# A change to a kernel

A Trainium2 kernel in raw Bass. Each change is traced through the code before it is run; then its result is given, and at the end why.

## The inputs

The reference program's inputs, by name, type and shape:

~~~text
x: float32 [16, 256, 128]
ctx_1024: float32 [16, 64, 128]
itok_BxS2_0_99: int32 [16, 64]
mask_1x1xSxS2_if1: int32 [1, 1, 256, 64]
mask_Bx1xSxS2_ff1: float32 [16, 1, 256, 64]
L0_xattn_Wq: float32 [128, 128]
L0_xattn_Wk: float32 [128, 128]
L0_xattn_Wv: float32 [128, 128]
L0_xattn_Wo: float32 [128, 128]
L0_xattn_bo: float32 [128]
L0_ffn_ln_g: float32 [128]
L0_ffn_ln_b: float32 [128]
L0_ffn_aw1: float32 [128, 512]
L0_ffn_ab1: float32 [512]
L0_ffn_aw2: float32 [512, 128]
L0_ffn_ab2: float32 [128]
L0_ffn_gate_w: float32 [128, 6]
L0_ffn_gate_b: float32 [6]
L0_ffn_ew1: float32 [6, 128, 256]
L0_ffn_eb1: float32 [6, 256]
L0_ffn_ew2: float32 [6, 256, 128]
L0_ffn_eb2: float32 [6, 128]
L0_ffn_gens: float32 [4, 128, 128]
L0_ffn_gc_w: float32 [256, 1]
L0_ffn_gc_b: float32 [1]
L1_xattn_Wq: float32 [128, 128]
L1_xattn_bq: float32 [128]
L1_xattn_Wk: float32 [128, 128]
L1_xattn_bk: float32 [128]
L1_xattn_Wv: float32 [128, 128]
L1_xattn_bv: float32 [128]
L1_xattn_Wo: float32 [128, 128]
L1_xattn_bo: float32 [128]
L1_ffn_Wg: float32 [128, 16]
L1_ffn_W1: float32 [16, 128, 256]
L1_ffn_b1: float32 [16, 256]
L1_ffn_W2: float32 [16, 256, 128]
L1_ffn_b2: float32 [16, 128]
L2_xattn_wq: float32 [128, 128]
L2_xattn_bq: float32 [128]
L2_xattn_wk: float32 [128, 128]
L2_xattn_bk: float32 [128]
L2_xattn_wv: float32 [128, 128]
L2_xattn_bv: float32 [128]
L2_xattn_wo: float32 [128, 128]
L2_xattn_bo: float32 [128]
L2_ffn_q_node_w: float32 [15, 128]
L2_ffn_q_node_b: float32 [15]
L2_ffn_q_w1: float32 [16, 128, 64]
L2_ffn_q_b1: float32 [16, 64]
L2_ffn_q_w2: float32 [16, 64, 128]
L2_ffn_q_b2: float32 [16, 128]
L2_ffn_k_node_w: float32 [15, 128]
L2_ffn_k_node_b: float32 [15]
L2_ffn_k_w1: float32 [16, 128, 64]
L2_ffn_k_b1: float32 [16, 64]
L2_ffn_k_w2: float32 [16, 64, 128]
L2_ffn_k_b2: float32 [16, 128]
L2_ffn_v_node_w: float32 [15, 128]
L2_ffn_v_node_b: float32 [15]
L2_ffn_v_w1: float32 [16, 128, 64]
L2_ffn_v_b1: float32 [16, 64]
L2_ffn_v_w2: float32 [16, 64, 128]
L2_ffn_v_b2: float32 [16, 128]
L3_xattn_Wq: float32 [16, 128, 8]
L3_xattn_bq: float32 [16, 8]
L3_xattn_Wk: float32 [16, 128, 8]
L3_xattn_bk: float32 [16, 8]
L3_xattn_Wv: float32 [16, 128, 8]
L3_xattn_bv: float32 [16, 8]
L3_xattn_Wo: float32 [128, 128]
L3_xattn_bo: float32 [128]
L3_ffn_weight_int8: int8 [128, 128]
L3_ffn_weight_scale: float32 [128, 1]
L3_ffn_bias: float32 [128]
~~~

## The kernel

This version passes the check below. Parts that the changes do not touch are left out, as marked.

~~~python
from contextlib import ExitStack
import concourse.bass as bass
from concourse import mybir
F32 = mybir.dt.float32
F32R = mybir.dt.float32r
BF16 = mybir.dt.bfloat16
I32 = mybir.dt.int32
I8 = mybir.dt.int8
ALU = mybir.AluOpType
ACT = mybir.ActivationFunctionType
AX = mybir.AxisListType
P = 128
B, S, SK = 16, 256, 64
T = B * S // P
TB = S // P
H, HD = 16, 8
# ... lines 17 to 22 left out
def need(eng, sem, value):
    if not isinstance(value, int) or value > 0:
        eng.wait_ge(sem, value)
# ... lines 26 to 29 left out
class Chain:
    def __init__(self, eng, sem):
        self.eng, self.sem, self.n = eng, sem, 0
    def __call__(self, ins, base=0):
        self.n += 1
        ins.then_inc(self.sem, 1)
        self.eng.wait_ge(self.sem, base + self.n)
def cols(pack, layout, name):
    lo, hi, rows = layout[name]
# ... lines 39 to 41 left out
        self.nc, self.ctx, self.A, self.lay = nc, ctx, A, layouts
# ... lines 43 to 45 left out
        self.pack = {}
    def sb(self, name, shape, dt=F32):
        return self.ctx.enter_context(self.nc.sbuf_tensor(name, shape, dt))
    def gpsimd_dma_sem(self, name):
        return self.ctx.enter_context(self.nc.semaphore(name))
    def w(self, pack, name):
        lo, hi, rows = self.lay[pack][name]
        return self.pack[pack][0:rows, lo:hi]
class Stage:
    def __init__(self, core, name):
        self.core, self.name, self.nc = core, name, core.nc
# ... lines 57 to 63 left out
    def sb(self, name, shape, dt=F32):
        return self.stack.enter_context(self.nc.sbuf_tensor(f"{self.name}_{name}", shape, dt))
    def ps(self, name, shape, dt=F32):
        return self.stack.enter_context(self.nc.psum_tensor(f"{self.name}_{name}", shape, dt))
    def sem(self, name):
        sem = self.stack.enter_context(self.nc.semaphore(f"{self.name}_{name}"))
        self.used.append(sem.num)
        return sem
# ... lines 72 to 90 left out
    def on_vector(dve):
        dve.tensor_scalar(ve[:], var, EPS, None, ALU.add).then_inc(s_ve, 1)
        dve.wait_ge(s_sd, 1)
        link = Chain(dve, s_own)
        link(dve.reciprocal(out, sd[:]))
        link(dve.tensor_tensor(nt[:], ve[:], out, ALU.mult))
        link(dve.tensor_tensor(nt[:], nt[:], out, ALU.mult))
        link(dve.tensor_scalar(nt[:], nt[:], -0.5, 1.5, ALU.mult, ALU.add))
        link(dve.tensor_tensor(out, out, nt[:], ALU.mult))
# ... lines 100 to 110 left out
    def on_tensor(pe):
        if key_mask:
            pe.wait_ge(s_c, 1)
        for n in range(2):
            ctx = kc[:, 8 * n:8 * n + 8, :] if key_mask else c2[:, 8 * n:8 * n + 8, 0, :]
            for g in range(NQ):
                need(pe, s_l, NQ * n + g - 1)
                pe.matmul(pk[g % 2][0:3 * HR, :], w("wk3")[:, 3 * HR * g:3 * HR * g + 3 * HR], ctx, start=True, stop=True).then_inc(s_k, 1)
        for b in range(B):
            pe.matmul(pv[b // 4][:, P * (b % 4):P * (b % 4) + P], c2[:, b, :, :], w("wv"), start=True, stop=True).then_inc(s_v, 1)
# ... lines 121 to 136 left out
        lo = slice(HR, 2 * HR)
# ... lines 138 to 154 left out
def prep_mha(core, L, key_mask, statistics=False):
# ... lines 156 to 158 left out
        on_tensor, on_scalar, on_vector = prep_parts(core, L, key_mask, st, pk, pv)
        if statistics:
            bn, s_bn = st.sb("bn", [P, T, 6]), st.sem("bn")
# ... lines 162 to 187 left out
def prep_key_mask(core, stack):
    core.keep = stack.enter_context(core.nc.sbuf_tensor("keep", [P, B * SK], F32))
# ... lines 190 to 199 left out
    sb = lambda name, shape, dt=F32: stack.enter_context(core.nc.sbuf_tensor(f"{name}{L}", shape, dt))
    mask.keep, mask.any_word = mask.raw if mask.raw.dtype == F32 else sb("keep", [P, n, SK]), sb("any_word", [1, 1], I32)
def mask_parts(core, L, mask, st, pm):
    lo, lor = st.sb(f"lo{L}", [P, P]), st.sb(f"lor{L}", [1, 1])
    s_m, s_t, s_own = st.sem(f"mask_m{L}"), st.sem(f"mask_t{L}"), st.sem(f"mask_own{L}")
    def on_tensor(pe):
        pe.wait_ge(s_m, 1)
        pe.transpose(pm, lo[:], core.w("ctx", "ident")).then_inc(s_t, 1)
    def on_vector(dve):
        link = Chain(dve, s_own)
        dve.memset(lo[:], 1.0)
        link(dve.tensor_scalar(mask.keep[:], mask.raw[:], 0.0, None, ALU.not_equal))
        dve.tensor_reduce(lo[:, 0:1], mask.keep[:], AX.XY, ALU.min).then_inc(s_m, 1)
        dve.wait_ge(s_t, 1)
        link(dve.tensor_reduce(lor[:], pm[0:1, :], AX.X, ALU.min))
        dve.tensor_scalar(mask.any_word[:], lor[:], -1.0, 1.0, ALU.mult, ALU.add)
    return on_tensor, on_vector
def mha(core, L, mask=None, key_mask=False):
    X, MV, RS = core.X, core.MV, core.RS
    KS, VB = core.KS[L], core.VB[L]
    ident = core.w("ctx", "ident")
# ... lines 221 to 225 left out
    QB, KB, QT = 3, 4, 4
    QS = QT * P
    SC = HD ** -0.5
    with Stage(core, f"mha{L}") as st:
        two = lambda name, shape, dt=F32: [st.sb(f"{name}{u}", shape, dt) for u in range(2)]
        xh = st.sb("xh", [P, QT, P])
# ... lines 232 to 240 left out
            xT, at, aT = st.sb("xT", [P, QS]), st.sb("at", [P, P]), two("aT", [P, P])
# ... lines 242 to 245 left out
        rc, bn = two("rc", [P, CH, 2]), two("bn", [P, 6])
# ... lines 247 to 257 left out
        pY, pN = pYb[:, 0:P], pYb[0:2 * H, P:P + S]
        names = "nb xh bo k xTp xT qp qh q S nm nh nx nTp nT ST G P O OT V rc at aTp aT Y X bn msk zt one zero qw mw".split()
        s = {n: st.sem(n) for n in names}
        s_ld = [st.sem(f"stacked{u}") for u in range(QB)]
        s_m = [st.sem(f"shift{u}") for u in range(2)]
        LD, LM, LW = 16 * 3, 16, 16 * 2
        rs_act, rs_dve = token_scales(core, st, MV[:, :, 1], RS[:], "a")
        blk = st.block()
        live = lambda t: 0 <= t < T
# ... lines 267 to 394 left out
            def x_evac(q):
                act.wait_ge(s["xTp"], q + 1)
                need(act, s["qp"], q)
                act.activation(xT[:], pQ[:], ACT.Copy).then_inc(s["xT"], 1)
# ... lines 399 to 451 left out
        def _(dve):
            def pipeline(masked):
# ... lines 454 to 457 left out
                def largest(t):
                    dve.wait_ge(s["S"], t + 1)
                    if masked:
                        mi = t % TB if mask.shared else t
                        kp = mask.keep[:, mi:mi + 1, :]
                        link(dve.tensor_scalar(fill[:], kp, -mask.fill_value, mask.fill_value, ALU.mult, ALU.add))
                        link(dve.tensor_tensor(pS[:], pS[:], kp.to_broadcast([P, H, SK]), ALU.mult))
                        link(dve.tensor_tensor(pS[:], pS[:], fill[:].to_broadcast([P, H, SK]), ALU.add))
                    dve.tensor_reduce(nm[:, t, :], pS[:], AX.X, ALU.max, negate=True).then_inc(s["nm"], 1)
                def split_shift(b):
                    dve.wait_ge(s["nm"], TB * b + 2)
                    need(dve, s["nTp"], b - 1)
                    src = nm[:, TB * b:TB * b + TB, :].rearrange("p v (g h) -> p v g h", h=NH)
# ... lines 471 to 473 left out
                def masked_T(b, i):
                    dve.wait_ge(s["ST"], TB * b + i + 1)
                    for v in range(TB):
                        mi = v if mask.shared else TB * b + v
                        kp = mask.keep[:, mi:mi + 1, :]
# ... lines 479 to 483 left out
                        for m in range(4):
                            for j in range(4):
                                cols = slice(P * v + 32 * m, P * v + 32 * m + 32)
                                dve.tensor_copy(WF[32 * j:32 * j + 32, :, cols], WT[32 * m:32 * m + 32, :, j, :])
                                ins = dve.tensor_copy(KF[32 * j:32 * j + 32, cols], kT[32 * m:32 * m + 32, 32 * (j % 2):32 * (j % 2) + 32])
                        link(ins)
# ... lines 490 to 497 stand in the diff
                        dve.reciprocal(rc[r % 2][:], pVc[:, :, 2 * HD:VW]).then_inc(s["rc"], 1)
                    if even(t) and live(t - 2):
                        split_shift((t - 2) // TB)
                    if live(t - HT):
                        need(dve, s["aTp"], r)
                        dve.wait_ge(s["rc"], r + 1)
                        dve.tensor_tensor(at[:].rearrange("p (c h d) -> p c h d", h=2, d=HD),
                                          pVc[:, :, 0:2 * HD].rearrange("p c (h d) -> p c h d", d=HD),
                                          rc[r % 2][:].unsqueeze(3).to_broadcast([P, CH, 2, HD]), ALU.mult).then_inc(s["at"], 1)
                    if live(t - HT - 1):
                        x = t - HT - 1
# ... lines 509 to 514 stand in the diff
                    if masked and live(t - UN):
                        masked_T((t - UN) // TB, (t - UN) % TB)
                    if t % QT == 2 and live(t + 6):
                        q_low(quad(t + 6))
                    if live(t - HT - 1):
                        dve.wait_ge(s["bn"], x + 1)
# ... lines 521 to 547 left out
def live(b):
    return not isinstance(b, int) or 0 <= b < B
MARK = -3e38
def prep_top(core):
    w = lambda n: core.w("top", n)
    with Stage(core, "ptop") as st:
# ... lines 554 to 569 left out
        def _(act):
            for n in range(2):
# ... lines 572 to 574 left out
                src = pv[:, n, :].rearrange("p (b k) -> p b k", k=SK)
# ... lines 576 to 581 left out
def attention_top(core):
    X, MV, RS = core.X, core.MV, core.RS
    ident = core.w("ctx", "ident")
# ... lines 585 to 588 left out
        xh, xT, qT = two("xh", [P, TB, P]), two("xT", [P, S]), two("qT", [P, S])
# ... lines 590 to 594 left out
        bn, mv = st.sb("bn", [P, TB, 6]), st.sb("mv", [P, TB, 2])
# ... lines 596 to 598 left out
        pY = st.ps("pY", [P, 512])
# ... lines 600 to 645 left out
            def x_evac(b, u):
                need(act, s["xTp"], b + 1)
                need(act, s["qp"], b - 1)
                act.activation(xT[u][:], pQ[:, 0:S], ACT.Copy).then_inc(s["xT"], 1)
# ... lines 650 to 653 left out
            def slot(b, u):
                if live(b - 1):
                    need(act, s["PTp"], b)
                    need(act, s["Y"], b - 2)
                    act.activation(PT[1 - u][:], pT[:, 0:S], ACT.Copy).then_inc(s["PT"], 1)
                if live(b):
                    need(act, s["nm"], b + 1)
                    need(act, s["pk"], b - 1)
                    for j in range(TB):
                        ins = act.activation(pr[u][:, j, :], sc[u][:, j, :], ACT.Exp, bias=nm[u][:, j:j + 1])
                    ins.then_inc(s["P"], 1)
                if live(b + 2):
                    x_evac(b + 2, u)
                    q_evac(b + 2, u)
# ... lines 668 to 674 left out
            def slot(b):
                need(pool, s["xh"], b + 1)
                xs = X[:, bass.ds(TB * b, TB), :]
                pool.tensor_tensor(xs, xs, w("bo").rearrange("p (t d) -> p t d", t=TB), ALU.add).then_inc(s["bo"], 1)
# ... lines 679 to 768 left out
    ident = core.w("ctx", "ident")
# ... lines 770 to 789 left out
            pool.tensor_tensor(core.up_l[:], w("up"), core.up_h[:], ALU.subtract)
# ... lines 791 to 867 left out
GT = 4
NG = T // GT
# ... lines 870 to 879 left out
def ffn_moe_rotated(core):
    X, MV, RS = core.X, core.MV, core.RS
    ident = core.w("ctx", "ident")
# ... lines 883 to 888 left out
        xh = [st.sb(f"xh{u}", [P, GT, P]) for u in range(2)]
        xT = [st.sb(f"xT{u}", [P, GT * P]) for u in range(2)]
        xTh = [st.sb(f"xTh{u}", [P, GT * P], F32R) for u in range(2)]
        xTl = [st.sb(f"xTl{u}", [P, GT * P], F32R) for u in range(2)]
        hid = [st.sb(f"hid{u}", [P, 2, GT * P]) for u in range(2)]
# ... lines 894 to 902 left out
        bn = st.sb("bn", [P, GT, 6])
        mv = st.sb("mv", [P, GT, 2])
        pX, pG, pI, pA = (st.ps(n, [P, 512]) for n in ("pX", "pG", "pI", "pA"))
        pH = [st.ps(f"pH{u}", [P, 512]) for u in range(2)]
# ... lines 907 to 937 left out
            def up(g, u, p):
                if p == 0:
                    need(pe, s["xs"], g + 1)
                for c in range(2):
                    k0 = slice(EH * p + P * c, EH * p + P * c + P)
                    need(pe, s["h"], 2 * NP * g + 2 * p + c - 1)
                    pe.matmul(pH[c][:], core.up_h[:, k0], xTh[u][:], start=True, stop=False)
                    pe.matmul(pH[c][:], core.up_h[:, k0], xTl[u][:], start=False, stop=False)
                    pe.matmul(pH[c][:], core.up_l[:, k0], xTh[u][:], start=False, stop=True).then_inc(s["H"], 1)
# ... lines 947 to 986 left out
            def x_evac(g, u):
                need(act, s["xTp"], g + 1)
                need(act, s["H"], 2 * NP * (g - 1))
                act.activation(xT[u][:], pX[:], ACT.Identity, bias=w("ln_b"), scale=w("ln_g")).then_inc(s["xT"], 1)
# ... lines 991 to 1060 left out
            def split(g, u):
                need(dve, s["xT"], g + 1)
                need(dve, s["H"], 2 * NP * (g - 1))
                dve.tensor_copy(xTh[u][:], xT[u][:]).then_inc(s["hi"], 1)
                need(dve, s["hi"], g + 1)
                dve.tensor_tensor(xTl[u][:], xT[u][:], xTh[u][:], ALU.subtract).then_inc(s["xs"], 1)
            def gating(g, u, part):
                n = [(0, 7, 12)[part]]
                def link(ins):
                    n[0] += 1
                    ins.then_inc(s["own"], 1)
                    dve.wait_ge(s["own"], GATE * g + n[0])
# ... lines 1073 to 1174 left out
            tail(NG - 1, 1)
            tail_gate(NG - 1, 1)
            final(NG - 1, 1)
# ... lines 1178 to 1185 stand in the diff
    w = lambda n: core.w("route", n)
    slots = core.slots
# ... lines 1188 to 1194 stand in the diff
        hit = st.sb("hit", [P, 4 * P])
        cand, thr, cnt, ge = (st.sb(n, [P, 2]) for n in ("cand", "thr", "cnt", "ge"))
        dg, rows = st.sb("dg", [N1, 2 * N1]), st.sb("rows", [P, 2 * N1])
# ... lines 1198 to 1207 stand in the diff
        bt = lambda a: a.unsqueeze(2).to_broadcast(SH)
        be = lambda a: a.unsqueeze(1).to_broadcast(SH)
        @blk.tensor
        def _(pe):
            def turn(g):
                pe.wait_ge(s["xh"], g + 1)
                if g >= 2:
                    pe.wait_ge(s["xT"], g - 1)
                for j in range(GT):
                    ins = pe.transpose(pX[g % 2][:, P * j:P * j + P], XH[:, GT * g + j, :], ident)
                ins.then_inc(s["xTp"], 1)
            turn(0)
            for g in range(NG):
# ... lines 1221 to 1223 left out
                for j in range(GT):
                    at = (GT * g + j) * N1
                    ins = pe.matmul(pL[:, at:at + N1], xT[g % 2][:, P * j:P * j + P], w("Wg"), start=True, stop=True)
                ins.then_inc(s["L"], 1)
            pe.wait_ge(s["mvp"], 1)
            for j in range(4):
                ins = pe.transpose(pM[:, P * j:P * j + P], mv[:].rearrange("p t e -> p (t e)")[:, P * j:P * j + P], ident)
            ins.then_inc(s["MTp"], 1)
# ... lines 1232 to 1249 stand in the diff
            for g in range(NG):
                act.wait_ge(s["xTp"], g + 1)
                if g >= 2:
                    act.wait_ge(s["L"], g - 1)
# ... lines 1254 to 1263 stand in the diff
                for t in range(GT * g, GT * g + GT):
                    ins = dve.tensor_scalar(XH[:, t, :], X[:, t, :], MV[:, t, 0:1], RS[:, t:t + 1], ALU.subtract, ALU.mult)
                ins.then_inc(s["xh"], 1)
            dve.wait_ge(s["L"], NG)
            L3 = pL[:].rearrange("p (t e) -> p t e", e=N1)
            link(dve.tensor_reduce(mx[:], L3, AX.X, ALU.max))
            dve.tensor_tensor(ex[:], L3, bt(mx[:]), ALU.subtract).then_inc(s["dx"], 1)
            dve.wait_ge(s["ex"], 1)
# ... lines 1272 to 1278 left out
            link(dve.tensor_tensor(oh[:], oh[:], bt(mx[:]), ALU.is_equal))
            dve.tensor_tensor(mv[:], oh[:], bt(vv[:]), ALU.mult).then_inc(s["mvp"], 1)
            dve.memset(thr[:], 0.0)
            link(dve.memset(cand[:], 1.0))
# ... lines 1283 to 1299 stand in the diff
            dve.wait_ge(s["tot"], BITS + 1)
            link(dve.tensor_scalar(ge[:, 0:1], pC[:, 0:1], -1.0, float(CAP), ALU.mult, ALU.add))
            dve.tensor_scalar(dg[:, 0:N1], ident[0:N1, 0:N1], thr[0:N1, 0:1], None, ALU.mult).then_inc(s["own"], 1)
            link.n += 1
            dve.wait_ge(s["own"], link.n)
            dve.tensor_scalar(dg[:, N1:2 * N1], ident[0:N1, 0:N1], ge[0:N1, 0:1], None, ALU.mult).then_inc(s["dgr"], 1)
# ... lines 1306 to 1317 stand in the diff
                    link(last)
                    a, b = b, a
                dve.tensor_copy(cb[:], a[:]).then_inc(s["ca"], 1)
            tiles_before(ca)
            link(dve.tensor_tensor(kp[:], mv[:], be(rows[:, 0:N1]), ALU.is_gt))
            dve.wait_ge(s["prf"], 1)
# ... lines 1324 to 1326 left out
            dve.tensor_tensor(kp[:], kp[:], ex[:], ALU.add).then_inc(s["eqr"], 1)
            dve.wait_ge(s["eqr"], 2)
            tiles_before(kp)
            link(dve.tensor_reduce(sm[:], kp[:], AX.X, ALU.add))
            dve.wait_ge(s["prf"], 2)
            link(dve.tensor_tensor(ex[:], P3, be(w("base")), ALU.add))
            link(dve.tensor_tensor(ex[:], ex[:], kp[:], ALU.mult))
# ... lines 1334 to 1466 stand in the diff
                dve.tensor_tensor(x4, x4, YG[:, GT * g:GT * g + GT, :], ALU.add).then_inc(s["own"], 1)
                dve.wait_ge(s["own"], g + 1)
                for j in range(GT):
                    ins = dve.bn_stats(bn[:, j, :], X[:, GT * g + j, :])
                ins.then_inc(s["bn"], 1)
                dve.wait_ge(s["bn"], g + 1)
                for j in range(GT):
# ... lines 1474 to 1485 stand in the diff
                g = t // GT
                if g >= 4 and t % GT == 0:
                    pool.wait_ge(s_g[g % 4], 16 * GT * (g // 4))
                pool.indirect_dma_start(YG[:, t, :], None, core.ys[:, :], bass.IndirectOffsetOnAxis(ap=core.slots[:, t:t + 1], axis=0),
                                        bounds_check=N1 * CAP - 1, oob_is_err=False).then_inc(s_g[g % 4], 16)
NT, LW, NLEAF = 3, 64, 16
NCH = NLEAF * LW // P
STEPS = NT * NCH
SELP = 64
MIXC = NCH * P + P
BIG = 2.0 ** 100
GT_P = GT * P
def tree_buffers(core, stack):
    sb = lambda name, shape, dt: stack.enter_context(core.nc.sbuf_tensor(name, shape, dt))
# ... lines 1500 to 1526 stand in the diff
    w = lambda n: core.w("tree", n)
    SC = float(P) ** -0.5
    with Stage(core, "tree") as st:
        two = lambda name, shape, dt=F32: [st.sb(f"{name}{u}", shape, dt) for u in range(2)]
        xh, xT = st.sb("xh", [P, GT, P]), st.sb("xT", [P, GT_P])
# ... lines 1532 to 1535 left out
        oh = st.sb("oh", [P, GT, NT + 1, 4, NLEAF])
# ... lines 1537 to 1542 left out
        bn, mv = two("bn", [P, 6]), two("mv", [P, 2])
        pX, pS, pT, pO = (st.ps(n, [P, 512]) for n in ("pX", "pS", "pT", "pO"))
        pH = [st.ps(f"pH{u}", [P, 512]) for u in range(2)]
        pY = [st.ps(f"pY{u}", [P, 512]) for u in range(2)]
# ... lines 1547 to 1552 left out
        def _(pe):
# ... lines 1554 to 1564 left out
            def select(g, u, n):
# ... lines 1566 to 1569 left out
                for j in range(GT):
                    src = oh[:, j, 2 * n:2 * n + 2, :, :].rearrange("p n r l -> p (n r l)")
# ... lines 1572 to 1612 left out
            def turn(g, u, j):
                t = GT * g + j
                need(pe, s["P"], t + 1)
                need(pe, s["PT"], t)
                if j == 0:
                    need(pe, s["v"], g + 1)
                for n in range(TB):
                    ins = pe.transpose(pT[:, P * n:P * n + P], pr[j % 2][:, P * n:P * n + P], ident)
                ins.then_inc(s["PTp"], 1)
# ... lines 1622 to 1672 left out
            def x_evac(g, u):
                need(act, s["xTp"], g + 1)
                need(act, s["xs"], g)
                act.activation(xT[:], pX[:], ACT.Copy).then_inc(s["xT"], 1)
# ... lines 1677 to 1726 left out
                def link(n, ins):
                    ins.then_inc(s["own"], 1)
                    need(dve, s["own"], LINKS * g + n)
# ... lines 1730 to 1733 left out
                    dve.tensor_tensor(xTl[u][:], xT[:], xTh[u][:], ALU.subtract).then_inc(s["xs"], 1)
# ... lines 1735 to 1746 left out
                    dve.tensor_tensor(r4[:], go[:, :, 7:15, :], r3f.unsqueeze(3).to_broadcast([P, GT * NT, 8, 2]), ALU.mult).then_inc(s["zero"], 1)
# ... lines 1748 to 1759 left out
                        dve.tensor_scalar(sel[u][:, p, :], pX[:], w("part")[:, 3:4], w("part")[:, 4 + p % 2:5 + p % 2],
                                          ALU.subtract, ALU.mult).then_inc(s["sel"], 1)
# ... lines 1762 to 1764 left out
                dve.scalar_tensor_tensor(hl[k % 2][:], pH[k % 2][:], 0.0, hh[k % 2][:], ALU.max, ALU.subtract).then_inc(s["lo"], 1)
# ... lines 1766 to 1814 left out
def quantised_linear(core):
    X, MV, RS, XH = core.X, core.MV, core.RS, core.XH
    ident = core.w("ctx", "ident")
# ... lines 1818 to 1823 left out
        am, amr, one, xs = st.sb("am", [P, NG]), st.sb("amr", [P, P]), st.sb("one", [1, P]), st.sb("xs", [P, 2])
        pA, pB = st.ps("pA", [P, 512]), st.ps("pB", [P, 512])
        pT = [st.ps(f"pT{u}", [P, 1024], BF16) for u in range(2)]
        pY = [st.ps(f"pY{u}", [P, 512]) for u in range(2)]
# ... lines 1828 to 1838 left out
            def turn(g):
                pe.wait_ge(s["xq"], g + 1)
                if g >= 2:
                    pe.wait_ge(s["qT"], g - 1)
                for j in range(GT):
                    ins = pe.transpose(pT[g % 2][:, P * j:P * j + P], XQ[:, GT * g + j, :], idb[:])
                ins.then_inc(s["qTp"], 1)
# ... lines 1846 to 1870 left out
                pool.tensor_tensor(x4, x4, w("bias").unsqueeze(1).to_broadcast([P, GT, P]), ALU.add).then_inc(s["out"], 1)
# ... lines 1872 to 1915 left out
def place(core, stack, names):
    for name in names:
        width = max(hi for _, hi, _ in core.lay[name].values())
        core.pack[name] = stack.enter_context(core.nc.sbuf_tensor("w_" + name, [P, width], F32))
def load_later(core, sp):
    A = core.A
    core.loads = 0
# ... lines 1923 to 1931 left out
def load(core):
    A = core.A
    with Stage(core, "load") as st:
        s_first, s_bn = st.sem("first"), st.sem("bn")
        bn = st.sb("bn", [P, T, 6])
# ... lines 1937 to 1952 left out
def four_layers(nc, A, layouts):
    with ExitStack() as ctx:
        core = Core(nc, ctx, A, layouts)
        core.loaded = ctx.enter_context(nc.semaphore("loaded"))
        core.stored = ctx.enter_context(nc.semaphore("stored"))
        core.x_loaded = [ctx.enter_context(nc.semaphore(f"x_loaded{q}")) for q in range(NG)]
        core.KT, core.KS, core.VB = {}, {}, {}
        core.XH = core.sb("XH", [P, T, P])
        place(core, ctx, PACKS)
        core.W8i = core.sb("W8i", [P, P // 4], I32)
        core.raw2, core.raw3 = core.sb("raw2", [P, TB, SK], I32), core.sb("raw3", [P, T, SK])
        core.slots = core.sb("slots", [P, T], I32)
        core.xs = nc.dram_tensor("slots_in", [N1 * CAP, P], F32, kind="Internal").ap()
        core.qd = nc.dram_tensor("queries", [2, NG, P, GT * P], F32, kind="Internal").ap()
        core.md = nc.dram_tensor("shifts", [B, 2 * H, S], F32, kind="Internal").ap()
        core.ys = nc.dram_tensor("slots_out", [N1 * CAP, P], F32, kind="Internal").ap()
        sb = lambda stack, name, shape, dt=F32: stack.enter_context(nc.sbuf_tensor(name, shape, dt))
# ... lines 1970 to 1985 left out
        with ExitStack() as layer:
            core.KT[1], core.VWo = sb(layer, "KT1", [P, B * SK]), sb(layer, "VWo", [P, B, P])
            prep_top(core)
# ... lines 1989 to 2005 stand in the diff
            prep_mha(core, 3, False)
            mha(core, 3, masks[3])
        quantised_linear(core)
def packs(I):
# ... lines 2010 to 2023 left out
    def heads(first):
        own = (pidx[:, None] % HR // HD == np.arange(NH)[None]).astype(np.float32)
# ... lines 2026 to 2039 left out
    A = lambda k: np.asarray(I[n + k])
# ... lines 2041 to 2051 left out
    A = lambda k: np.asarray(I[n + k])
# ... lines 2053 to 2067 left out
    mixes = []
    for b1, b2 in zip(trees("b1"), trees("b2")):
        own = np.where(chosen, b1.reshape(1, -1), np.float32(0))
# ... lines 2071 to 2073 left out
    part = np.stack([copy <= 1, copy == 2, copy == 3, copy == 0, pidx < SELP, pidx >= SELP], 1).astype(np.float32)
# ... lines 2075 to 2083 left out
def pack_layout(pack):
    lay, at = {}, 0
    for name, a in pack:
        lay[name] = (at, at + a.shape[1], a.shape[0])
        at += a.shape[1]
    return lay
def kernel(**inputs):
# ... lines 2091 to 2093 left out
    I = {name: np.asarray(a) for name, a in inputs.items()}
    parts = packs(I)
    layouts = {name: pack_layout(pack) for name, pack in parts.items()}
    arrays = {name: np.concatenate([np.concatenate([a, np.zeros((P - a.shape[0], a.shape[1]), a.dtype)]) for _, a in pack], 1)
              for name, pack in parts.items()}
    arrays["x"] = I["x"].reshape(B * S, P)
    arrays["itok"] = I["itok_BxS2_0_99"].reshape(1, B * SK)
    arrays["mask2"] = I["mask_1x1xSxS2_if1"].reshape(S, SK)
# ... lines 2102 to 2108 stand in the diff
         for name, a in arrays.items()}
    A["out"] = nc.dram_tensor("out_0_dram", [B * S, P], F32, kind="ExternalOutput").ap()
    four_layers(nc, A, layouts)
    r = run_bass_kernel_spmd(nc, [{f"in_{name}_dram": a for name, a in arrays.items()}], core_ids=[0])
    return r.results[0]["out_0_dram"].reshape(B, S, P)
~~~

## The check

Each version is built for the chip and then run in the instruction-level simulator with its race detector on. The run must end, and the outputs must be finite and agree with the reference within bounds. A version can fail by a data race, a semaphore race, a deadlock, NaN or inf, wrong values, a read of memory that it has not written, or a refusal by the build. The simulator fills memory that was never written with NaN and refuses most reads of bytes that still belong to an earlier tile.

## Change 1, to the kernel above

~~~diff
--- before.py
+++ after.py
@@ -490,8 +490,6 @@
                     link(dve.tensor_tensor(pST[:], pST[:], KF[:].unsqueeze(1).to_broadcast([P, CU, S]), ALU.mult))
                     dve.tensor_tensor(pST[:], pST[:], WF[:], ALU.add).then_inc(s["G"], 1)
                 for t in range(FIRST, LAST):
-                    if live(t):
-                        largest(t)
                     if live(t - HT):
                         r = t - HT
                         dve.wait_ge(s["V"], r + 1)
@@ -509,6 +507,8 @@
                         dve.wait_ge(s["Y"], x + 1)
                         dve.wait_ge(s["bo"], x // TB + 1)
                         dve.tensor_tensor(X[:, x, :], pY, X[:, x, :], ALU.add).then_inc(s["X"], 1)
+                    if live(t):
+                        largest(t)
                     if live(t - HT - 1):
                         dve.wait_ge(s["X"], x + 1)
                         dve.bn_stats(bn[x % 2][:], X[:, x, :]).then_inc(s["bn"], 1)
@@ -1178,8 +1178,9 @@
 N1, H1 = 16, 256
 CAP = -(-5 * T * P // (4 * N1))
 BITS = 28
+ZF = 4
 SUB = [(0, P), (P, P), (2 * P, CAP - 2 * P)]
-def route_top1(core):
+def route_top1(core, masks):
     X, MV, RS = core.X, core.MV, core.RS
     nc = core.nc
     ident = core.w("ctx", "ident")
@@ -1188,7 +1189,13 @@
     with Stage(core, "route") as st:
         XH = core.XH
         xT = [st.sb(f"xT{u}", [P, GT * P]) for u in range(2)]
-        ex, oh, mv, ca, cb, kp = (st.sb(n, [P, T, N1]) for n in ("ex", "oh", "mv", "ca", "cb", "kp"))
+        ex, oh, mv = (st.sb(n, [P, T, N1]) for n in ("ex", "oh", "mv"))
+        ca, cb, cc, kp = (st.sb(n, [P, T, N1], BF16) for n in ("ca", "cb", "cc", "kp"))
+        below, one16 = st.sb("below", [P, P], BF16), st.sb("one16", [P, P], BF16)
+        WC = STEPS * P
+        raw_w = [core.EW[:, WC * n:WC * n + WC] for n in range(2)]
+        raw_mix = [core.EW[:, 2 * WC:2 * WC + MIXC], core.EW[:, 0:MIXC]]
+        t1, t2, t3 = (st.sb(n, [P, MIXC], BF16) for n in ("t1", "t2", "t3"))
         mx, sm, vv = (st.sb(n, [P, T]) for n in ("mx", "sm", "vv"))
         MT = st.sb("MT", [P, 4 * P])
         ones = st.sb("ones", [P, 4 * P])
@@ -1198,10 +1205,15 @@
         zero = st.sb("zero", [P, P])
         pX = [st.ps(f"pX{u}", [P, 512]) for u in range(2)]
         pL, pM, pC, pP, pR = (st.ps(n, [P, 512]) for n in ("pL", "pM", "pC", "pP", "pR"))
-        names = "xh xTp xT L own cnt tot thr dx ex mvp MTp rowsp dgr eqr ca prf zst sl zfill".split()
+        names = "xh xTp xT L own cnt tot thr dx ex mvp MTp rowsp dgr eqr ca prf zst sl zfill high piece t1 t2 t3 bw mix0 mix1".split()
         s = {n: st.sem(n) for n in names}
         s["scat"] = core.gpsimd_dma_sem("scattered")
         rs_act, rs_dve = token_scales(core, st, MV[:, :, 1], RS[:], "a")
+        prep = prep_parts(core, 2, False, st, [pX[0][:], pX[1][:]], [pL[:], pM[:], pP[:], pR[:]])
+        mask_prep = [mask_parts(core, L, masks[L], st, pC[:, P * (L - 2):P * (L - 2) + P]) for L in (2, 3)]
+        halves = [(w1, w2) for w1, w2 in ((core.w1h, core.w1l), (core.w2h, core.w2l))]
+        MIXR = (P, SELP)
+        PIECE, HALF = STEPS * P // 6, MIXC // 2
         blk = st.block()
         SH = [P, T, N1]
         te = lambda t: t[:].rearrange("p (t e) -> p t e", e=N1)
@@ -1232,18 +1244,20 @@
             def totals(k):
                 pe.wait_ge(s["cnt"], k + 1)
                 pe.matmul(pC[:, 0:1], w("same"), cnt[:, 0:1], start=True, stop=True).then_inc(s["tot"], 1)
-            with pe.Fori(0, BITS // 4) as i:
-                for q in range(4):
-                    totals(4 * i + q)
-            totals(BITS)
+            for k in range(BITS + 1):
+                totals(k)
             pe.wait_ge(s["dgr"], 1)
             pe.matmul(pR[:, 0:2 * N1], ones[0:N1, 0:P], dg[:], start=True, stop=True).then_inc(s["rowsp"], 1)
             for n in range(2):
                 src = (ca, kp)[n]
                 pe.wait_ge(s["eqr"], n + 1)
-                pe.matmul(pP[:], w("below"), src[:].rearrange("p t e -> p (t e)"), start=True, stop=False)
+                pe.matmul(pP[:], below[:], src[:].rearrange("p t e -> p (t e)"), start=True, stop=False)
                 pe.wait_ge(s["ca"], n + 1)
-                pe.matmul(pP[:], ones[:, 0:P], cb[:].rearrange("p t e -> p (t e)"), start=False, stop=True).then_inc(s["prf"], 1)
+                pe.matmul(pP[:], one16[:], cb[:].rearrange("p t e -> p (t e)"), start=False, stop=True).then_inc(s["prf"], 1)
+            pe.wait_ge(s["sl"], 1)
+            prep[0](pe)
+            for on_tensor, _ in mask_prep:
+                on_tensor(pe)
         @blk.scalar
         def _(act):
             rs_act(act)
@@ -1254,10 +1268,27 @@
                 act.activation(xT[g % 2][:], pX[g % 2][:], ACT.Copy).then_inc(s["xT"], 1)
             act.wait_ge(s["dx"], 1)
             act.activation(ex[:], ex[:], ACT.Exp).then_inc(s["ex"], 1)
+            act.wait_ge(core.trees_loaded, 16 * 2)
+            for n, (high, _) in enumerate(halves):
+                act.activation(high[:], raw_w[n], ACT.Copy).then_inc(s["high"], 1)
+            act.activation(below[:], w("below"), ACT.Copy).then_inc(s["bw"], 1)
+            act.wait_ge(s["zst"], 1)
+            act.activation(one16[:], ones[:, 0:P], ACT.Copy).then_inc(s["bw"], 1)
+            for n, rows in enumerate(MIXR):
+                q = slice(0, rows)
+                need(act, s["piece"], 12 + 8 * n)
+                act.wait_ge(s[f"mix{n}"], 16)
+                act.activation(t1[q, :], raw_mix[n][q, :], ACT.Copy).then_inc(s["t1"], 1)
+                act.wait_ge(s["piece"], 12 + 8 * n + 2)
+                act.activation(t2[q, :], raw_mix[n][q, :], ACT.Copy).then_inc(s["t2"], 1)
+                act.wait_ge(s["t1"], n + 1)
+                act.activation(t3[q, :], t1[q, :], ACT.Identity, scale=core.w("tree", "part")[q, 0:1]).then_inc(s["t3"], 1)
+            prep[1](act)
         @blk.vector
         def _(dve):
             link = Chain(dve, s["own"])
             dve.memset(ones[:], 1.0)
+            dve.memset(core.mix[SELP:P, 1, :], 0.0)
             dve.memset(zero[:], 0.0).then_inc(s["zst"], 1)
             rs_dve(dve)
             for g in range(NG):
@@ -1283,17 +1314,41 @@
             dve.wait_ge(s["MTp"], 1)
             link(dve.tensor_copy(MT[:], pM[:]))
             own0 = link.n
+            def tree_piece(k):
+                need(dve, s["piece"], k)
+                if k < 12:
+                    n, c = divmod(k, 6)
+                    high, low = halves[n]
+                    at = slice(PIECE * c, PIECE * c + PIECE)
+                    dve.wait_ge(s["high"], n + 1)
+                    dve.tensor_tensor(low[:, at], raw_w[n][:, at], high[:, at], ALU.subtract).then_inc(s["piece"], 1)
+                    return
+                n, step = divmod(k - 12, 8)
+                step, h = divmod(step, 2)
+                q, at = slice(0, MIXR[n]), slice(HALF * h, HALF * h + HALF)
+                part = lambda i: core.w("tree", "part")[q, i:i + 1]
+                if step == 0:
+                    dve.wait_ge(s["t1"], n + 1)
+                    dve.tensor_tensor(raw_mix[n][q, at], raw_mix[n][q, at], t1[q, at], ALU.subtract).then_inc(s["piece"], 1)
+                elif step == 1:
+                    dve.wait_ge(s["t2"], n + 1)
+                    dve.tensor_tensor(raw_mix[n][q, at], raw_mix[n][q, at], t2[q, at], ALU.subtract).then_inc(s["piece"], 1)
+                elif step == 2:
+                    dve.wait_ge(s["t3"], n + 1)
+                    dve.scalar_tensor_tensor(t3[q, at], t2[q, at], part(1), t3[q, at], ALU.mult, ALU.add).then_inc(s["piece"], 1)
+                else:
+                    dve.scalar_tensor_tensor(core.mix[q, n, at], raw_mix[n][q, at], part(2), t3[q, at], ALU.mult, ALU.add).then_inc(s["piece"], 1)
             def search(k):
                 dve.scalar_tensor_tensor(hit[:], MT[:], cand[:, 0:1], ones[:], ALU.is_ge, ALU.mult, accum_out=cnt[:, 0:1]).then_inc(s["cnt"], 1)
+                tree_piece(k)
                 dve.wait_ge(s["tot"], k + 1)
                 dve.tensor_scalar(ge[:, 0:1], pC[:, 0:1], float(CAP), w("pow2")[:, bass.ds(k, 1)], ALU.is_ge, ALU.mult).then_inc(s["thr"], 1)
                 dve.wait_ge(s["thr"], 2 * k + 1)
                 dve.tensor_scalar(cand[:, 0:1], thr[:, 0:1], ge[:, 0:1], w("pow2")[:, bass.ds(k + 1, 1)], ALU.add, ALU.add).then_inc(s["own"], 1)
                 dve.tensor_scalar(thr[:, 0:1], thr[:, 0:1], ge[:, 0:1], None, ALU.add).then_inc(s["thr"], 1)
                 dve.wait_ge(s["own"], own0 + k + 1)
-            with dve.Fori(0, BITS // 4) as i:
-                for q in range(4):
-                    search(4 * i + q)
+            for k in range(BITS):
+                search(k)
             dve.wait_ge(s["thr"], 2 * BITS)
             link.n = own0 + BITS
             dve.scalar_tensor_tensor(hit[:], MT[:], thr[:, 0:1], ones[:], ALU.is_gt, ALU.mult, accum_out=cnt[:, 0:1]).then_inc(s["cnt"], 1)
@@ -1306,12 +1361,13 @@
             dve.wait_ge(s["rowsp"], 1)
             link(dve.tensor_copy(rows[:], pR[:, 0:2 * N1]))
             link(dve.tensor_tensor(ca[:], mv[:], be(rows[:, 0:N1]), ALU.is_equal))
+            dve.wait_ge(s["bw"], 2)
             dve.tensor_tensor(ca[:], ca[:], oh[:], ALU.mult).then_inc(s["eqr"], 1)
             dve.wait_ge(s["eqr"], 1)
             def tiles_before(src):
                 link(dve.memset(cb[:, 0:1, :], 0.0))
                 link(dve.tensor_copy(cb[:, 1:T, :], src[:, 0:T - 1, :]))
-                a, b = cb, ex
+                a, b = cb, cc
                 for d in (1, 2, 4, 8, 16):
                     dve.tensor_copy(b[:, 0:d, :], a[:, 0:d, :])
                     last = dve.tensor_tensor(b[:, d:T, :], a[:, d:T, :], a[:, 0:T - d, :], ALU.add)
@@ -1334,133 +1390,124 @@
             link(dve.tensor_reduce(mx[:], ex[:], AX.X, ALU.add))
             link(dve.tensor_scalar(sm[:], sm[:], -float(2 * N1 * CAP), float(2 * N1 * CAP), ALU.mult, ALU.add))
             dve.tensor_tensor(slots[:], sm[:], mx[:], ALU.add).then_inc(s["sl"], 1)
-            split_trees(core, st, dve)
+            prep[2](dve)
+            for _, on_vector in mask_prep:
+                on_vector(dve)
         @blk.sync
         def _(sp):
-            sp.dma_start(core.pack["tree_full"][:], core.A["tree_full"]).then_inc(core.trees_loaded, 16)
+            A = core.A
+            for n in range(2):
+                lo, hi, _ = core.lay["tree_full"][f"w{n + 1}"]
+                sp.dma_start(raw_w[n], A["tree_full"][:, lo:hi]).then_inc(core.trees_loaded, 16)
+            mix_lo = core.lay["tree_full"]["mixqk"][0]
+            sp.dma_start(raw_mix[0], A["tree_full"][:, mix_lo:mix_lo + MIXC]).then_inc(s["mix0"], 16)
             sp.wait_ge(s["zst"], 1)
-            for q in range(N1 * CAP // P):
-                sp.dma_start(core.xs[P * q:P * q + P, :], zero[:]).then_inc(s["zfill"], 16)
+            for q in range(ZF):
+                n = N1 * CAP // P // ZF
+                sp.dma_start(core.xs[P * n * q:P * n * (q + 1), :].rearrange("(q p) d -> p q d", p=P),
+                             zero[:].unsqueeze(1).to_broadcast([P, n, P])).then_inc(s["zfill"], 16)
+            sp.wait_ge(s["piece"], 6)
+            sp.dma_start(raw_mix[1], A["tree_full"][:, mix_lo + MIXC:mix_lo + 2 * MIXC]).then_inc(s["mix1"], 16)
+            sp.wait_ge(s["piece"], BITS)
+            for e in range(N1):
+                sp.dma_start(core.EW1[:, e, :], A["L1_W1"][e]).then_inc(core.experts_loaded, 16)
+                sp.dma_start(core.EW2[:, e, :, :], A["L1_W2"][e].rearrange("(c h) d -> h c d", c=2)).then_inc(core.experts_loaded, 16)
+            sp.wait_ge(core.experts_loaded, 16 * 2 * N1)
         @blk.gpsimd
         def _(pool):
             pool.wait_ge(s["sl"], 1)
-            pool.wait_ge(s["zfill"], 16 * (N1 * CAP // P))
+            pool.wait_ge(s["zfill"], 16 * ZF)
             for t in range(T):
                 pool.indirect_dma_start(core.xs[:, :], bass.IndirectOffsetOnAxis(ap=slots[:, t:t + 1], axis=0), XH[:, t, :], None,
                                         bounds_check=N1 * CAP - 1, oob_is_err=False).then_inc(s["scat"], 16)
             pool.wait_ge(s["scat"], 16 * T)
-def expert_slots(eng, slot):
-    for q in range(4):
-        slot(q, q)
-    with eng.Fori(1, N1 // 4 - 1) as i:
-        for q in range(4):
-            slot(4 * i + q, q)
-    for q in range(4):
-        slot(N1 - 4 + q, q)
-def run_experts(core, masks):
+def run_experts(core):
     X, MV = core.X, core.MV
     ident = core.w("ctx", "ident")
     w = lambda n: core.w("route", n)
-    A = core.A
+    W1, W2 = core.EW1, core.EW2
+    XB = 4
     with Stage(core, "exp") as st:
         two = lambda name, shape: [st.sb(f"{name}{u}", shape) for u in range(2)]
-        four = lambda name, shape: [st.sb(f"{name}{v}", shape) for v in range(4)]
-        W1, W2, b2, xe = four("W1", [P, H1]), four("W2", [P, 2, P]), four("b2", [P, P]), four("xe", [P, 3, P])
+        xe = [st.sb(f"xe{v}", [P, 3, P]) for v in range(XB)]
         xT, hid, ye = two("xT", [P, CAP]), two("hid", [P, 2, CAP]), two("ye", [P, 3, P])
         YG = core.XH
-        bn, mv = st.sb("bn", [P, GT, 6]), st.sb("mv", [P, GT, 2])
+        bn, b2 = st.sb("bn", [P, GT, 6]), st.sb("b2", [P, N1 * P])
         pX = [st.ps(f"pX{u}", [P, 512]) for u in range(2)]
-        pH = [st.ps(f"pH{u}", [P, 512]) for u in range(2)]
+        pH = [st.ps(f"pH{u}", [P, 512]) for u in range(4)]
         pY = [st.ps(f"pY{u}", [P, 512]) for u in range(2)]
-        pM = [st.ps(f"pM{u}", [P, P]) for u in range(2)]
-        prep = prep_parts(core, 2, False, st, [pH[0][:], pH[1][:]], [pX[0][:], pX[1][:], pY[0][:], pY[1][:]])
-        mask_prep = [mask_parts(core, L, masks[L], st, pM[L - 2][:]) for L in (2, 3)]
-        names = "xTp xT H h Yp Y own bn".split()
+        names = "xTp xT H h Yp Y own bn b2".split()
         s = {n: st.sem(n) for n in names}
-        s_ld, s_st = [st.sem(f"ld{v}") for v in range(4)], [core.gpsimd_dma_sem(f"rows_stored{u}") for u in range(2)]
+        s_ld, s_st = [st.sem(f"ld{v}") for v in range(XB)], [core.gpsimd_dma_sem(f"rows_stored{u}") for u in range(2)]
         s_g = [core.gpsimd_dma_sem(f"gathered{u}") for u in range(4)]
         blk = st.block()
-        LD = 5 * 16 // 4
+        FULL = 2 * P
         @blk.sync
         def _(sp):
-            def load(e, q):
-                need(sp, s["Yp"], e - 3)
-                need(sp, s["Y"], e - 3)
-                sp.dma_start(W1[q][:], A["L1_W1"][bass.ds(e, 1), :, :].rearrange("e d h -> (e d) h")).then_inc(s_ld[q], 16)
-                sp.dma_start(W2[q][:], A["L1_W2"][bass.ds(e, 1), :, :].rearrange("e (c h) d -> (e h) c d", c=2)).then_inc(s_ld[q], 16)
-                sp.dma_start(b2[q][:], A["L1_b2"][bass.ds(e, 1), :].to_broadcast([P, P])).then_inc(s_ld[q], 16)
-                sp.dma_start(xe[q][:, 0:2, :], core.xs[bass.ds(CAP * e, 2 * P), :].rearrange("(t p) d -> p t d", t=2)).then_inc(s_ld[q], 16)
-                sp.dma_start(xe[q][0:CAP - 2 * P, 2, :], core.xs[bass.ds(CAP * e + 2 * P, CAP - 2 * P), :]).then_inc(s_ld[q], 16)
-            expert_slots(sp, load)
+            for e in range(N1):
+                v = e % XB
+                need(sp, s["xTp"], e - XB + 1)
+                sp.dma_start(xe[v][:, 0:2, :], core.xs[CAP * e:CAP * e + FULL, :].rearrange("(t p) d -> p t d", t=2)).then_inc(s_ld[v], 16)
+                sp.dma_start(xe[v][0:CAP - FULL, 2, :], core.xs[CAP * e + FULL:CAP * e + CAP, :]).then_inc(s_ld[v], 16)
+                if e == 1:
+                    sp.dma_start(b2[:], core.A["L1_b2"].to_broadcast([P, N1 * P])).then_inc(s["b2"], 16)
         @blk.tensor
         def _(pe):
-            def turn(e, q):
-                u = q % 2
-                pe.wait_ge(s_ld[q], LD * (e - q + 4))
+            def turn(e):
+                pe.wait_ge(s_ld[e % XB], 32 * (e // XB + 1))
                 need(pe, s["xT"], e - 1)
                 for j, (o, n) in enumerate(SUB):
-                    ins = pe.transpose(pX[u][:, o:o + n], xe[q][0:n, j, :], ident[0:n, 0:n])
+                    ins = pe.transpose(pX[e % 2][:, o:o + n], xe[e % XB][0:n, j, :], ident[0:n, 0:n])
                 ins.then_inc(s["xTp"], 1)
-            def up(e, q):
-                need(pe, s["xT"], e + 1)
+            def up(e):
+                pe.wait_ge(s["xT"], e + 1)
                 for c in range(2):
-                    need(pe, s["h"], 2 * e + c - 1)
-                    pe.matmul(pH[c][:, 0:CAP], W1[q][:, P * c:P * c + P], xT[q % 2][:], start=True, stop=True).then_inc(s["H"], 1)
-            def down(e, q):
-                u = q % 2
-                need(pe, s["h"], 2 * e + 2)
+                    need(pe, s["h"], 2 * (e - 2) + c + 1)
+                    pe.matmul(pH[2 * (e % 2) + c][:, 0:CAP], W1[:, e, P * c:P * c + P], xT[e % 2][:], start=True, stop=True).then_inc(s["H"], 1)
+            def down(e):
+                pe.wait_ge(s["h"], 2 * e + 2)
                 need(pe, s["Y"], e - 1)
                 for j, (o, n) in enumerate(SUB):
                     for c in range(2):
-                        ins = pe.matmul(pY[u][0:n, P * j:P * j + P], hid[u][:, c, o:o + n], W2[q][:, c, :], start=(c == 0), stop=(c == 1))
+                        ins = pe.matmul(pY[e % 2][0:n, P * j:P * j + P], hid[e % 2][:, c, o:o + n], W2[:, e, c, :], start=(c == 0), stop=(c == 1))
                 ins.then_inc(s["Yp"], 1)
-            def slot(e, q):
-                if not isinstance(e, int) or e + 1 < N1:
-                    turn(e + 1, (q + 1) % 4)
-                up(e, q)
-                if not isinstance(e, int) or e > 0:
-                    down(e - 1, (q - 1) % 4)
-            turn(0, 0)
-            expert_slots(pe, slot)
-            down(N1 - 1, 3)
-            pe.wait_ge(s["Y"], N1)
-            prep[0](pe)
-            for on_tensor, _ in mask_prep:
-                on_tensor(pe)
+            turn(0)
+            for e in range(N1):
+                if e + 1 < N1:
+                    turn(e + 1)
+                up(e)
+                if e > 0:
+                    down(e - 1)
+            down(N1 - 1)
         @blk.scalar
         def _(act):
-            def slot(e, q):
+            for e in range(N1):
                 for c in range(2):
-                    need(act, s["H"], 2 * e + c + 1)
+                    act.wait_ge(s["H"], 2 * e + c + 1)
                     need(act, s["Yp"], e - 1)
-                    act.activation(hid[q % 2][:, c, :], pH[c][:, 0:CAP], ACT.Gelu_apprx_tanh,
-                                   bias=w("b1")[:, bass.ds(2 * e + c, 1)]).then_inc(s["h"], 1)
-            expert_slots(act, slot)
-            prep[1](act)
+                    act.activation(hid[e % 2][:, c, :], pH[2 * (e % 2) + c][:, 0:CAP], ACT.Gelu_apprx_tanh,
+                                   bias=w("b1")[:, 2 * e + c:2 * e + c + 1]).then_inc(s["h"], 1)
         @blk.vector
         def _(dve):
-            def x_evac(e, q):
-                need(dve, s["xTp"], e + 1)
+            def x_evac(e):
+                dve.wait_ge(s["xTp"], e + 1)
                 need(dve, s["H"], 2 * (e - 1))
-                dve.tensor_copy(xT[q % 2][:], pX[q % 2][:, 0:CAP]).then_inc(s["xT"], 1)
-            def rows_out(e, q):
-                u = q % 2
-                need(dve, s["Yp"], e + 1)
+                dve.tensor_copy(xT[e % 2][:], pX[e % 2][:, 0:CAP]).then_inc(s["xT"], 1)
+            def rows_out(e):
+                u = e % 2
+                dve.wait_ge(s["Yp"], e + 1)
                 need(dve, s_st[u], 16 * (e - u))
                 for j, (o, n) in enumerate(SUB):
-                    ins = dve.tensor_tensor(ye[u][0:n, j, :], pY[u][0:n, P * j:P * j + P], b2[q][0:n, :], ALU.add)
+                    ins = dve.tensor_tensor(ye[u][0:n, j, :], pY[u][0:n, P * j:P * j + P], b2[0:n, P * e:P * e + P], ALU.add)
                 ins.then_inc(s["Y"], 1)
-            def slot(e, q):
-                if not isinstance(e, int) or e + 1 < N1:
-                    x_evac(e + 1, (q + 1) % 4)
-                if not isinstance(e, int) or e > 0:
-                    rows_out(e - 1, (q - 1) % 4)
-            x_evac(0, 0)
-            expert_slots(dve, slot)
-            rows_out(N1 - 1, 3)
-            prep[2](dve)
-            for _, on_vector in mask_prep:
-                on_vector(dve)
+            x_evac(0)
+            dve.wait_ge(s["b2"], 16)
+            for e in range(N1):
+                if e + 1 < N1:
+                    x_evac(e + 1)
+                if e > 0:
+                    rows_out(e - 1)
+            rows_out(N1 - 1)
             for g in range(NG):
                 dve.wait_ge(s_g[g % 4], 16 * GT * (g // 4 + 1))
                 x4 = X[:, GT * g:GT * g + GT, :]
@@ -1474,12 +1521,11 @@
                     dve.bn_aggr(MV[:, GT * g + j, :], bn[:, j, :])
         @blk.gpsimd
         def _(pool):
-            def store(e, q):
-                u = q % 2
-                need(pool, s["Y"], e + 1)
-                pool.dma_start(core.ys[bass.ds(CAP * e, 2 * P), :].rearrange("(t p) d -> p t d", t=2), ye[u][:, 0:2, :]).then_inc(s_st[u], 16)
-                pool.dma_start(core.ys[bass.ds(CAP * e + 2 * P, CAP - 2 * P), :], ye[u][0:CAP - 2 * P, 2, :]).then_inc(s_st[u], 16)
-            expert_slots(pool, store)
+            for e in range(N1):
+                u = e % 2
+                pool.wait_ge(s["Y"], e + 1)
+                pool.dma_start(core.ys[CAP * e:CAP * e + FULL, :].rearrange("(t p) d -> p t d", t=2), ye[u][:, 0:2, :]).then_inc(s_st[u], 16)
+                pool.dma_start(core.ys[CAP * e + FULL:CAP * e + CAP, :], ye[u][0:CAP - FULL, 2, :]).then_inc(s_st[u], 16)
             for u in range(2):
                 pool.wait_ge(s_st[u], 16 * N1)
             for t in range(T):
@@ -1500,27 +1546,6 @@
     core.w1h, core.w2h = sb("w1h", [P, STEPS * P], F32R), sb("w2h", [P, STEPS * P], F32R)
     core.w1l, core.w2l = sb("w1l", [P, STEPS * P], F32R), sb("w2l", [P, STEPS * P], F32R)
     core.mix = sb("mix", [P, 2, MIXC], BF16)
-def split_trees(core, st, dve):
-    w = lambda n: core.w("tree_full", n)
-    dve.wait_ge(core.trees_loaded, 16)
-    link = Chain(dve, st.sem("split"))
-    t1, t2 = st.sb("t1", [P, MIXC], BF16), st.sb("t2", [P, MIXC], BF16)
-    r = st.sb("r", [P, MIXC])
-    dve.memset(core.mix[SELP:P, 1, :], 0.0)
-    for full, hi, lo in ((w("w1"), core.w1h, core.w1l), (w("w2"), core.w2h, core.w2l)):
-        link(dve.tensor_copy(hi[:], full))
-        dve.tensor_tensor(lo[:], full, hi[:], ALU.subtract)
-    part = lambda rows, i: core.w("tree", "part")[0:rows, i:i + 1]
-    for n, (name, rows) in enumerate((("mixqk", P), ("mixv", SELP))):
-        q = slice(0, rows)
-        out = core.mix[q, n, :]
-        link(dve.tensor_copy(t1[q, :], w(name)))
-        link(dve.tensor_tensor(r[q, :], w(name), t1[q, :], ALU.subtract))
-        link(dve.tensor_copy(t2[q, :], r[q, :]))
-        link(dve.tensor_tensor(r[q, :], r[q, :], t2[q, :], ALU.subtract))
-        link(dve.tensor_scalar(t1[q, :], t1[q, :], part(rows, 0), None, ALU.mult))
-        link(dve.scalar_tensor_tensor(t1[q, :], t2[q, :], part(rows, 1), t1[q, :], ALU.mult, ALU.add))
-        link(dve.scalar_tensor_tensor(out, r[q, :], part(rows, 2), t1[q, :], ALU.mult, ALU.add))
 def attention_trees(core):
     X, MV, RS = core.X, core.MV, core.RS
     ident = core.w("ctx", "ident")
@@ -1989,17 +2014,19 @@
             attention_top(core)
         masks = {2: Mask(core.raw2, -1e-9, True), 3: Mask(core.raw3, NEG, False)}
         with ExitStack() as stack:
-            core.trees_loaded = ctx.enter_context(nc.semaphore("trees_loaded"))
+            core.trees_loaded, core.experts_loaded = (ctx.enter_context(nc.semaphore(n)) for n in ("trees_loaded", "experts_loaded"))
             for L in (2, 3):
                 mask_buffers(core, L, masks[L], stack)
             with ExitStack() as trees:
                 tree_buffers(core, trees)
-                with ExitStack() as layer:
-                    place(core, layer, ["tree_full"])
-                    route_top1(core)
                 with ExitStack() as layer2:
                     attention_buffers(2, layer2)
-                    run_experts(core, masks)
+                    with ExitStack() as experts:
+                        core.EW = sb(experts, "EW", [P, 2 * N1 * H1])
+                        core.EW1 = core.EW[:, 0:N1 * H1].rearrange("p (e h) -> p e h", h=H1)
+                        core.EW2 = core.EW[:, N1 * H1:2 * N1 * H1].rearrange("p (e c d) -> p e c d", e=N1, c=2)
+                        route_top1(core, masks)
+                        run_experts(core)
                     mha(core, 2, masks[2])
                 attention_trees(core)
             attention_buffers(3, stack)
@@ -2102,7 +2129,7 @@
     arrays["mask3"] = I["mask_Bx1xSxS2_ff1"].reshape(B * S, SK)
     arrays["W8"] = np.ascontiguousarray(I["L3_ffn_weight_int8"].T).view(np.int32)
     for key in ("W1", "W2", "b2"):
-        arrays["L1_" + key] = I["L1_ffn_" + key]
+        arrays["L1_" + key] = I["L1_ffn_" + key].reshape(1, -1) if key == "b2" else I["L1_ffn_" + key]
     arrays = {name: np.ascontiguousarray(a) for name, a in arrays.items()}
     nc = bacc.Bacc("TRN2", target_bir_lowering=False, num_devices=1)
     A = {name: nc.dram_tensor(f"in_{name}_dram", a.shape, mybir.dt.from_np(a.dtype), kind="ExternalInput").ap()
~~~

### Trace

1. Hunks in diff order.
   - `mha`: `largest(t)` moves behind the V, shift, `at` and Y work of slot t (`pS`, `fill`, `nm`).
   - `route_top1`: `ca, cb, cc, kp`, `below` and `one16` are BF16. Raw tree weights are views of `core.EW`. `t1..t3` and semaphores `high piece t1 t2 t3 bw mix0 mix1` are new. `prep_parts` and `mask_parts` move in, on `pX pL pM pP pR pC`.
   - `search` is unrolled with `tree_piece(k)` inside. Zero fill is 4 DMAs. Expert weights load into `EW`.
   - `run_experts`: resident W1/W2, four `xe`, one `b2`, four `pH` banks, Python loops.
   - `split_trees` is removed, contexts are regrouped, and `L1_b2` becomes one row.

2. `largest` moved. Can `split_shift` lack its count? At even t, b=(t-2)//2 and it waits `nm` >= 2b+2 = t. Maxima 0..t-1 were issued in earlier slots, giving t. At t=2 that is 2, at t=16 it is 16. Does V(t-HT) need `nm(t)`? It belongs to an older tile. The order of the tensor queue is left out, so a tensor instruction that needs `nm(t)` ahead of V(t-HT) cannot be excluded. The printed waits form no cycle.

3. `EW` extents. WC = 24*128 = 3072. `raw_w` covers 0..3071 and 3072..6143. `raw_mix[0]` covers 6144..7295, inside 8192. `raw_mix[1]` covers 0..1151, over `raw_w[0]`. Can its DMA overtake readers? Sync waits `piece` >= 6. Pieces 0..5 are the six 512-column reads of `raw_w[0]`, each behind `high` >= 1, so ScalarE's read is also over. `high` itself follows `trees_loaded` >= 32, both DMAs complete. Closed.

4. Piece schedule. Pieces 0..11 are the two subtractions.
   - For n=0, k=12,13 subtract `t1`. ScalarE waits 14 and writes `t2`. k=14,15 wait `t2` >= 1. k=16,17 wait `t3` >= 1. k=18,19 write `mix`.
   - For n=1, ScalarE waits 20 before rewriting `t1`, then `mix1` >= 16, then 22 before `t2`. The last piece is k=27, making 28 = BITS.
   - HALF = 576, and twice that is 1152.
   - Each piece also waits `piece` >= k, which covers same-engine reads after writes. ScalarE's own read of `t1` has `act.wait_ge(s["t1"], n + 1)`.

5. Could these waits lock? Piece 0 needs `high`, which needs `ex` and the loads, both before the search. Piece 20 needs `mix1`, which needs `piece` 6 and the `zst` wait passed earlier on sync. No edge returns to a later search step. The Chain count is intact: `tree_piece` never touches `own`, and `link.n = own0 + BITS` stays right.

6. Is the rest of `mix` written? `core.mix[SELP:P, 1, :]` gets the memset, and rows 0..63 of n=1 and all rows of n=0 get pieces. The memset of `ones` carries no increment, while ScalarE waits `zst` from a later VectorE instruction. The Trainium skill calls the VectorE queue strict FIFO, and the increment sits on the later memset's completion. Closed.

7. BF16 exactness. `ca` and `kp` hold 0 or 1. Prefix sums over 32 tiles reach at most 31, exact in BF16, and the matmuls sum in fp32 PSUM. `tiles_before` swaps five times and ends in `cc`, copied to `cb`. `ex` is no longer scratch there. PE reads `below` and `one16` after `eqr`, which VectorE raises after `bw` >= 2. The second call rewrites `cb` only after `prf` >= 1. `sm` is F32 for the reduce. Values hold.

8. Prep in route reuses PSUM. PE waits `sl`. Before it VectorE has linked `ex = P3 + base` (last `pP` read), and `rows` from `pR`, `MT` from `pM` and the logits are older still. Mask transposes share bank `pC`: does L=3's write collide with the L=2 reduce? L=3's `s_m` increment comes after `link(dve.tensor_reduce(lor...))` of L=2 has been waited. Ordered. `prep_parts` internals and the earlier load of raw masks are left out.

9. Zero fill: CAP = 320, 5120 rows, 40 blocks, n = 10 per DMA, and 4*10*128 = 5120. Pool waits 64. Expert loads start at `piece` >= 28, after every `EW` reader in steps 3 and 4. 32 DMAs give 512, and sync waits `16 * 2 * N1` = 512 inside the block. PE reads `W1` in the next stage, so order rests on the stage boundary, whose lines are left out but on which every stage depends.

10. Experts, by hand.
    - Loads: e=0..3 free; e=4 waits `xTp` >= 1. `turn(4)` waits 64 on slot 0, two pairs of 16. `turn(15)` waits 128.
    - `up(e)`: e=2, c=0 waits `h` >= 1, c=1 waits 2, matching bank reuse after two experts. e=15, c=1 waits 28 = 2*13+2.
    - `xT` reuse: `x_evac(2)` waits `H` >= 2, `up(0)` complete. `hid` reuse: expert 2 waits `Yp` >= 1.
    - `pY`: `down(2)` waits `Y` >= 1. `ye`: `rows_out(2)` waits 32, both stores; e=15 waits 16*14 = 224 = 7*32.
    - `b2` is waited at 16, and its DMA is issued at e=1 without needing VectorE progress.

11. Lock test for slot e: PE does `turn(e+1)` (needs `xT` e), `up(e)` (needs `xT` e+1), `down(e-1)`. VectorE does `x_evac(e+1)` (needs `H` 2e, from `up(e-1)`), then `rows_out(e-1)`. ScalarE e needs `Yp` e-1, from `down(e-2)`. All point backwards. Drain: `down(15)` then `rows_out(15)`, and the stores end at 256 per semaphore.

12. Space. Expert PSUM is 2+4+2 = 8 banks, exactly the eight of the Trainium skill's PSUM page. Route has 7. For SBUF, `EW` is 32768 bytes against 33792 for the old pack (8448 columns), and `t1..t3` are 6912 against 9216. Prep and `attention_buffers(2)` now coexist with route, with sizes left out; the full total cannot be formed.

13. Operands. `L1_b2` is [1, 2048], broadcast to [P, 2048]; slice 128e matches expert e. `Identity` with a [P,1] scale fits ScalarE's affine form. `mix_lo + MIXC` assumes mixv follows mixqk in the pack; that order is left out.

14. Weighing. The riskiest new access is the expert load over `EW`, closed by `sp.wait_ge(s["piece"], BITS)`; next is the `raw_mix[1]` load, closed by `piece` >= 6. The remaining doubt lies in the moved `largest` against an unseen tensor order, SBUF total and pack order. The forecast is a pass.

Verdict before the run: it passes the check (chance of passing: 77 in 100).

### Result

The version passed the check. It also gave the right result on a Trainium2 chip.

## Why change 1 passed

A near version failed with a semaphore race:

~~~text
SemaphoreRace: Activation (I-6972) waits for semaphore $115 route_mixes >= 16, which can be met by SP (I-7510) (incremented it to 16) and also by SP (I-7517) (incremented it to 32): on hardware the wait may pass after either.
~~~

From that version to this one:

~~~diff
--- before.py
+++ after.py
@@ -1206,5 +1206,5 @@
         pX = [st.ps(f"pX{u}", [P, 512]) for u in range(2)]
         pL, pM, pC, pP, pR = (st.ps(n, [P, 512]) for n in ("pL", "pM", "pC", "pP", "pR"))
-        names = "xh xTp xT L own cnt tot thr dx ex mvp MTp rowsp dgr eqr ca prf zst sl zfill high piece t1 t2 t3 bw mixes".split()
+        names = "xh xTp xT L own cnt tot thr dx ex mvp MTp rowsp dgr eqr ca prf zst sl zfill high piece t1 t2 t3 bw mix0 mix1".split()
         s = {n: st.sem(n) for n in names}
         s["scat"] = core.gpsimd_dma_sem("scattered")
@@ -1278,5 +1278,5 @@
                 q = slice(0, rows)
                 need(act, s["piece"], 12 + 8 * n)
-                act.wait_ge(s["mixes"], 16 * (n + 1))
+                act.wait_ge(s[f"mix{n}"], 16)
                 act.activation(t1[q, :], raw_mix[n][q, :], ACT.Copy).then_inc(s["t1"], 1)
                 act.wait_ge(s["piece"], 12 + 8 * n + 2)
@@ -1401,5 +1401,5 @@
                 sp.dma_start(raw_w[n], A["tree_full"][:, lo:hi]).then_inc(core.trees_loaded, 16)
             mix_lo = core.lay["tree_full"]["mixqk"][0]
-            sp.dma_start(raw_mix[0], A["tree_full"][:, mix_lo:mix_lo + MIXC]).then_inc(s["mixes"], 16)
+            sp.dma_start(raw_mix[0], A["tree_full"][:, mix_lo:mix_lo + MIXC]).then_inc(s["mix0"], 16)
             sp.wait_ge(s["zst"], 1)
             for q in range(ZF):
@@ -1408,5 +1408,5 @@
                              zero[:].unsqueeze(1).to_broadcast([P, n, P])).then_inc(s["zfill"], 16)
             sp.wait_ge(s["piece"], 6)
-            sp.dma_start(raw_mix[1], A["tree_full"][:, mix_lo + MIXC:mix_lo + 2 * MIXC]).then_inc(s["mixes"], 16)
+            sp.dma_start(raw_mix[1], A["tree_full"][:, mix_lo + MIXC:mix_lo + 2 * MIXC]).then_inc(s["mix1"], 16)
             sp.wait_ge(s["piece"], BITS)
             for e in range(N1):
~~~

The easiest place to break was the pair of raw-mix loads. Sync issues `raw_mix[0]`, the zero fills, then `raw_mix[1]` after `sp.wait_ge(s["piece"], 6)`. Pieces 0 to 5 subtract only the first weight matrix, so that wait says nothing about the first mix load having landed. Both loads can be in flight together.

The near version put both on `mixes`. ScalarE waited there for `16 * (n + 1)`, which is 16 at n=0. The message names that wait at >= 16 and two SP increments that can meet it, to 16 and to 32. They are the two `raw_mix` loads, the only instructions in the printed lines that increment `mixes`.

The deciding rule is in the message and in the Trainium skill's DMA page: when two DMAs in flight share a semaphore, completions of the later one can fill the count that is waited for. The wait could then pass before `raw_mix[0]` is whole; that chip outcome is not run.

Here `.then_inc(s["mix0"], 16)` and `.then_inc(s["mix1"], 16)` are separate, and `act.wait_ge(s[f"mix{n}"], 16)` can be met only by its own load. `trees_loaded` may be shared because its reader waits for the whole 32, and `experts_loaded` likewise for 512.

The trace in hindsight. The forecast was right. Steps 3 to 5 decided most of it: the overlay of `raw_mix[1]` on `raw_w[0]`, the piece counts 14, 20, 22 and 28, and the absence of a cycle recount correctly. Step 4 records `mix1` >= 16 but never asks why the two loads have separate semaphores, and step 5 tests that wait only for deadlock. The real risk was thus read past, and the two accesses that step 14 ranks as riskiest are both overwrites of `EW`. Steps 2, 8, 9, 12 and 13 rested in part on left-out lines: tensor order, prep internals, the stage boundary, the SBUF total and the pack order. The result settles these for this version: it builds, ends and gives right values.

To carry over. When a change adds several DMA loads with waits between them, check for each wait below a semaphore's full total whether a later DMA on it can be issued before the earlier one is known to have landed. A wait on another chain proves that only if the count it waits for comes after the landing; `piece` >= 6 here does not.
